# A change to a kernel

A Trainium2 kernel in Tile for eight cores. Each change is traced through the code before it is run; then its result is given, and at the end why.

## The inputs

From the reference program:

~~~python
kernel_name = 'mk_macaron_d2_jaxref_r4_27bbb6'
~~~

The reference program's inputs, by name, type and shape, before any split over the cores:

~~~text
L0_attn_x: bfloat16 [4, 1024, 256]
L0_attn_W: bfloat16 [32, 256]
L0_attn_b: bfloat16 [32]
L0_ffn_w_gate: bfloat16 [704, 256]
L0_ffn_w_up: bfloat16 [704, 256]
L0_ffn_w_down: bfloat16 [256, 704]
L1_attn_w_attn: bfloat16 [768, 256]
L1_attn_b_attn: bfloat16 [768]
L1_attn_w_proj: bfloat16 [256, 256]
L1_attn_b_proj: bfloat16 [256]
L1_ffn_gate_w: bfloat16 [256, 8]
L1_ffn_gate_b: bfloat16 [8]
L1_ffn_sw1: bfloat16 [1, 256, 512]
L1_ffn_sb1: bfloat16 [1, 512]
L1_ffn_sw2: bfloat16 [1, 256, 256]
L1_ffn_sb2: bfloat16 [1, 256]
L1_ffn_rw1: bfloat16 [8, 256, 512]
L1_ffn_rb1: bfloat16 [8, 512]
L1_ffn_rw2: bfloat16 [8, 256, 256]
L1_ffn_rb2: bfloat16 [8, 256]
~~~

## The kernel

This version passes the check below. Parts that the changes do not touch are left out, as marked.

~~~python
from contextlib import ExitStack
import numpy as np
import concourse.bass as bass
from concourse import mybir
from concourse.libnrt import (
    TRN2_NUM_CORES_PER_NODE,
    PhysicalAddress,
    get_dma_mask_from_physical,
    logical_to_physical_core_id,
)
BF = mybir.dt.bfloat16
F16 = mybir.dt.float16
F32 = mybir.dt.float32
I32 = mybir.dt.int32
AF = mybir.ActivationFunctionType
ALU = mybir.AluOpType
AX = mybir.AxisListType
NODE = TRN2_NUM_CORES_PER_NODE
GROUP = [list(range(8))]
BN = 44
WSC = 256.0
XSC = 16.0
HSC = 4.0
def input_shard_spec():
    return {
        "L0_attn_x": (("core_a", "core_b"), None, None),
        "L0_ffn_w_down": (("core_a", "core_b", "hbm"), None),
    }
def _arms():
    same = all(
        logical_to_physical_core_id(i, 0, trn_type="TRN2")
        == logical_to_physical_core_id(i, 1, trn_type="TRN2")
        for i in range(NODE)
    )
    return NODE if same else 4 * NODE
def _route(arm, rank):
    base = arm.logical - arm.logical % 8
    dst = logical_to_physical_core_id(base + rank, arm.node_id_4, trn_type="TRN2")
    pa = PhysicalAddress.from_phys(dst)
    mask = get_dma_mask_from_physical(int(arm) % NODE, dst)
    return pa, mask
def kernel(tc, ins, outs):
    nc = tc.nc
    with ExitStack() as st:
        _Kernel(tc, nc, ins, outs[0], st).run()
class _Kernel:
    def __init__(self, tc, nc, ins, out, st):
        self.rot = 0
        self.ps = None
        self.tc, self.nc, self.ins, self.out = tc, nc, ins, out
        self.keep = st.enter_context(tc.tile_pool(name="keep", bufs=1))
        self.st = st
        self.dram = st.enter_context(tc.tile_pool(name="dr", bufs=1, space=bass.MemoryType.DRAM))
    def weave(self, tasks):
        done, live = set(), [list(t) for t in tasks]
        while live:
            for t in list(live):
                if not set(t[2]) <= done:
                    continue
                if t[3] > 0:
                    t[3] -= 1
                    continue
                try:
                    next(t[1])
                except StopIteration:
                    live.remove(t)
                    done.add(t[0])
    def big(self, name="big"):
        return self.psum.tile([128, 2, 512], F32, name=name, tag="big", bufs=2)
    def cv(self, name="cv"):
        return self.psum.tile([128, 2, 512], F32, name=name, tag="cv", bufs=1)
    def any3(self, name):
        self.rot = (self.rot + 1) % 3
        return self.cv(name) if self.rot == 2 else self.big(name)
    def sm(self, shape=(128, 512), dt=F32, name="sm"):
        return self.psum.tile(list(shape), dt, name=name, tag="sm", bufs=self.nsm)
    def w(self, shape, dt, tag, bufs=2):
        return self.work.tile(list(shape), dt, name=tag, tag=tag, bufs=bufs)
    def k(self, shape, dt, name):
        return self.keep.tile(list(shape), dt, name=name)
    def phase(self, name):
        s = ExitStack()
        self.kp = s.enter_context(self.tc.tile_pool(name="kp" + name, bufs=1, reuse_waits="tile"))
        self.work = s.enter_context(self.tc.tile_pool(name="wk" + name, bufs=2, reuse_waits="tile"))
        return s
    def banks(self, name, nsm):
        if self.ps is not None:
            self.ps.close()
        self.nsm = nsm
        self.ps = ExitStack()
        self.psum = self.ps.enter_context(self.tc.tile_pool(
            name="ps" + name, bufs=2, space=bass.MemoryType.PSUM, reuse_waits="tile"))
    def one(self, name):
        return self.psum.tile([128, 512], F32, name=name, tag="one", bufs=2)
    def kk(self, shape, dt, name):
        return self.kp.tile(list(shape), dt, name=name)
    def load(self):
        nc, ins = self.nc, self.ins
        warm = self.warm = self.k([1, 8], F32, "warm")
        nc.vector.memset(warm[:], 0.0)
        nc.scalar.activation(warm[:], warm[:], AF.Silu)
        pid = nc.sync.partition_id()
        par = pid % 2
        self.parreg = par
        x = ins["L0_attn_x"]
        self.xin = self.kk([128, 4, 256], BF, "xin")
        wg = ins["L0_ffn_w_gate"][:, :].rearrange("(b j) k -> j b k", j=16)
        wu = ins["L0_ffn_w_up"][:, :].rearrange("(b j) k -> j b k", j=16)
        self.wgu_raw = self.kk([88, 2, 256], BF, "wgu_raw")
        for m, src in enumerate((wg, wu)):
            for i in range(2):
                nc.sync.dma_start(
                    out=self.wgu_raw[i * 44:(i + 1) * 44, m, :],
                    in_=src[bass.ds(pid * 2 + i, 1), :, :].rearrange("o b k -> (o b) k"),
                )
        self.wd_raw = self.kk([128, 176], BF, "wd_raw")
        for a in range(4):
            nc.scalar.dma_start(
                out=self.wd_raw[a * 32:(a + 1) * 32, :],
                in_=ins["L0_ffn_w_down"][:, a * 176:(a + 1) * 176],
            )
        nc.sync.dma_start(
            out=self.xin[:, 0:2, :], in_=x[0, bass.ds(par * 256, 256), :].rearrange("(t p) c -> p t c", p=128)
        )
        nc.sync.dma_start(
            out=self.xin[:, 2:4, :], in_=x[0, bass.ds(768 - par * 256, 256), :].rearrange("(t p) c -> p t c", p=128)
        )
        ident = np.eye(128, dtype=np.float32)
        kk = np.arange(128)[:, None]
        qq = np.arange(128)[None, :]
        mask = ((kk <= qq) & ~((qq % 2 == 1) & (kk == qq - 1))).astype(np.float32)
        flags = np.zeros((2, 128, 4), np.float32)
        for p in range(2):
            flags[p, :, 0] = p
            flags[p, :, 1] = 1 - p
        sel = np.zeros((128, 1024), np.float32)
        for e in range(8):
            sel[e, e * 128:(e + 1) * 128] = 1
        bones = np.zeros((128, 4), np.float32)
        for h in range(4):
            bones[h * 32:h * 32 + 16, h] = 1
        tab = nc.inline_tensor(np.concatenate([ident, mask, bones], 1), name="tab_const")
        ftab = nc.inline_tensor(flags, name="flag_const")
        stab = nc.inline_tensor(sel[:8], name="sel_const")
        tabs = self.k([128, 260], F32, "tabs")
        nc.scalar.dma_start(out=tabs[:], in_=tab[:, :])
        self.flags = self.k([128, 4], F32, "flags")
        nc.sync.dma_start(
            out=self.flags[:], in_=ftab[bass.ds(par, 1), :, :].rearrange("o p c -> (o p) c")
        )
        self.par, self.npar = self.flags[:, 0:1], self.flags[:, 1:2]
        self.idf = tabs[:, 0:128]
        self.id16 = self.k([128, 128], F16, "id16")
        self.idb = self.k([128, 128], BF, "idb")
        self.mask = self.k([128, 128], BF, "mask")
        self.bones = self.k([128, 4], BF, "bones")
        nc.vector.tensor_copy(self.id16[:], tabs[:, 0:128])
        nc.gpsimd.tensor_copy(self.idb[:], tabs[:, 0:128])
        nc.gpsimd.tensor_copy(self.mask[:], tabs[:, 128:256])
        nc.gpsimd.tensor_copy(self.bones[:], tabs[:, 256:260])
        self.ones = self.k([1, 512], BF, "ones")
        nc.vector.memset(self.ones[:], 1.0)
        self.zmat = self.k([128, 128], BF, "zmat")
        nc.vector.memset(self.zmat[:], 0.0)
        self.zrow = self.zmat[0:1, :]
        self.nhalf = self.k([128, 8], F32, "nhalf")
        nc.vector.memset(self.nhalf[:], -0.5)
        self.sel = self.k([8, 8, 128], F16, "sel")
        nc.gpsimd.dma_start(out=self.sel[:].rearrange("p a b -> p (a b)"), in_=stab[:, :])
        self.cw_raw = self.kk([32, 256], BF, "cw_raw")
        nc.scalar.dma_start(out=self.cw_raw[:], in_=ins["L0_attn_W"][:, :])
        self.cb = self.k([1, 32], BF, "cb")
        nc.scalar.dma_start(out=self.cb[:], in_=ins["L0_attn_b"][:].unsqueeze(0))
        self.gw = self.k([128, 2, 8], BF, "gw")
        nc.scalar.dma_start(out=self.gw[:], in_=ins["L1_ffn_gate_w"][:, :].rearrange("(c p) e -> p c e", p=128))
        self.gb = self.k([1, 8], BF, "gb")
        nc.scalar.dma_start(out=self.gb[:], in_=ins["L1_ffn_gate_b"][:].unsqueeze(0))
        self.b1_raw = self.k([36, 128], BF, "b1_raw")
        nc.scalar.dma_start(out=self.b1_raw[0:32, :], in_=ins["L1_ffn_rb1"][:, :].rearrange("e (m f) -> (e m) f", f=128))
# ... lines 180 to 185 left out
        ba = ins["L1_attn_b_attn"]
        nc.sync.dma_start(
            out=self.bpad[:, :, :, 0:16],
            in_=ba[0:512].rearrange("(o g h d) -> o g h d", o=1, g=8, h=4),
        )
        self.bv = self.k([128, 2], BF, "bv")
        nc.sync.dma_start(out=self.bv[:], in_=ba[512:768].rearrange("(c p) -> p c", p=128))
        self.bp = self.k([1, 256], BF, "bp")
        nc.sync.dma_start(out=self.bp[:], in_=ins["L1_attn_b_proj"][:].unsqueeze(0))
        zero = self.kk([128, 324], F16, "zero")
        nc.vector.memset(zero[:], 0.0)
        self.band = []
        for t in range(2):
            b = self.dram.tile([2, 20736], F16, name=f"band{t}")
# ... lines 200 to 202 left out
    def load_late(self):
# ... lines 204 to 206 left out
        self.w2 = self.k([128, 9, 2, 256], BF, "w2")
        nc.gpsimd.tensor_copy(self.w1[0:1, :, 0, 0:1], gate.unsqueeze(1).to_broadcast([1, 9, 1]))
        nc.gpsimd.tensor_copy(self.w2[0:1, :, 0, 0:1], gate.unsqueeze(1).to_broadcast([1, 9, 1]))
        for e in (8, 0, 1, 2, 3, 4, 5, 6, 7):
            r1 = ins["L1_ffn_rw1"][e] if e < 8 else ins["L1_ffn_sw1"][0]
            r2 = ins["L1_ffn_rw2"][e] if e < 8 else ins["L1_ffn_sw2"][0]
            nc.sync.dma_start(out=self.w1[:, e, :, :], in_=r1.rearrange("(c p) f -> p c f", p=128))
            nc.sync.dma_start(out=self.w2[:, e, :, :], in_=r2.rearrange("(c p) f -> p c f", p=128))
        self.wa_raw = self.k([128, 6, 256], BF, "wa_raw")
        nc.gpsimd.tensor_copy(self.wa_raw[0:1, 0, 0:1], gate)
        nc.sync.dma_start(out=self.wa_raw[:], in_=ins["L1_attn_w_attn"][:, :].rearrange("(n p) c -> p n c", p=128))
        self.wp_raw = self.k([128, 2, 256], BF, "wp_raw")
        nc.gpsimd.tensor_copy(self.wp_raw[0:1, 0, 0:1], gate)
        nc.sync.dma_start(out=self.wp_raw[:], in_=ins["L1_attn_w_proj"][:, :].rearrange("(n p) c -> p n c", p=128))
    def ln_stats(self, srcs):
        nc = self.nc
        n = len(srcs)
        mv = self.w([128, n, 2], F32, f"lnmv{n}", 3)
        for i, s in enumerate(srcs):
            st = self.w([128, 6], F32, "lnst", 4)
            nc.vector.bn_stats(st[:], s)
            nc.vector.bn_aggr(mv[:, i], st[:])
        ve = self.w([128, n], F32, f"lnve{n}", 3)
        rs = self.w([128, n], F32, f"lnrs{n}", 3)
        nb = self.w([128, n], F32, f"lnnb{n}", 3)
        nc.gpsimd.tensor_scalar(ve[:], mv[:, :, 1], 1e-5, None, ALU.add)
        nc.gpsimd.tensor_tensor(rs[:], ve[:], self.nhalf[:, 0:n], ALU.pow)
        nc.vector.scalar_tensor_tensor(nb[:], mv[:, :, 0], -1.0, rs[:], ALU.mult, ALU.mult)
        return [(rs[:, i:i + 1], nb[:, i:i + 1]) for i in range(n)]
    def apply(self, dst, src, sb):
        self.nc.scalar.activation(dst, src, AF.Identity, scale=sb[0], bias=sb[1])
    def exp01(self, dst, src, shape):
        nc = self.nc
        t = self.w(shape, F32, f"ex_t{shape[1]}")
        d = self.w(shape, F32, f"ex_d{shape[1]}")
        nc.scalar.activation(t[:], src, AF.Tanh, scale=0.5)
        nc.vector.tensor_scalar(d[:], t[:], -1.0, 1.0, ALU.mult, ALU.add)
        nc.vector.reciprocal(d[:], d[:])
        nc.vector.scalar_tensor_tensor(dst, t[:], 1.0, d[:], ALU.add, ALU.mult)
    def quant(self, src, p, nb, out, tag, floor=1e-12, sc=1.0, nudge=False, veng=None, oeng=None, nt=1):
        nc = self.nc
        veng, oeng = veng or nc.vector, oeng or nc.vector
        def bc(a):
            return a.unsqueeze(1).to_broadcast([p, 16, nb])
        am = self.w([128, nb], F32, tag + "am", 4)
        s = self.w([128, nb], F32, tag + "s", 4)
# ... lines 253 to 256 left out
        nc.vector.tensor_scalar(s[:p], am[:p], 1.0 / 6.0, floor, ALU.mult, ALU.max)
        nc.vector.reciprocal(rs[:p], s[:p])
        if nudge:
            nc.vector.tensor_scalar(rs[:p], rs[:p], 1.0 - 2.0**-14, None, ALU.mult)
        n = 16 * nb
        def qt(dt, tg, bufs=2):
            if n <= 256:
                t = self.w([128, 256], dt, tg + "s", bufs)[:, 0:n]
            else:
                t = self.w([128, 704], dt, tg, bufs)[:, 0:n]
            return t.rearrange("p (a b) -> p a b", b=nb)
# ... lines 268 to 280 left out
        def split(a):
            return a if nt == 1 else a.rearrange("p j (t b) -> p j t b", t=nt)
        oeng.tensor_tensor(out, split(q[:p]), split(bc(sh[:p])), ALU.mult)
        yield
# ... lines 285 to 336 left out
    def ffn_in(self, src, res):
# ... lines 338 to 342 left out
        xq = self.w([128, 16, 16], F16, "fxq", 3)
        yield from self.quant(xn[:], 128, 16, xq[:], "xq", sc=XSC, veng=nc.gpsimd)
        pt = self.sm((128, 2, 128), F16, "fxt")
        for kc in range(2):
# ... lines 347 to 352 left out
    def ffn_out(self, res, src, dst):
# ... lines 354 to 373 left out
        yield from self.quant(
            h[:], 128, BN, hq[:], "hq", floor=1e-12 * WSC * XSC, sc=HSC / (WSC * XSC),
            veng=nc.gpsimd, oeng=nc.gpsimd,
        )
        hqf = hq[:].rearrange("p j b -> p (j b)")
# ... lines 379 to 386 left out
        wd = self.wdn[:].rearrange("p r (c d) -> p r c d", c=6)
        po = self.sm((128, 256), F32, "fo")
        for c in range(6):
            w = min(128, 704 - c * 128)
            nc.tensor.matmul(
                po[:].rearrange("p (r d) -> p r d", r=8), ht[0:w, c, :], wd[0:w, :, c, :],
                start=c == 0, stop=c == 5,
            )
        nc.vector.scalar_tensor_tensor(dst, po[:], 0.5 / (WSC * HSC), src, ALU.mult, ALU.add)
    def ffn(self, src, dst):
        res = []
        yield from self.ffn_in(src, res)
        yield
        yield from self.ffn_out(res, src, dst)
    def conv_setup(self):
        nc = self.nc
        pt = self.sm((128, 2, 32), BF, "cwt")
        for kc in range(2):
            nc.tensor.transpose(pt[:, kc, :], self.cw_raw[:, kc * 128:(kc + 1) * 128], self.idb[0:32, 0:32])
        self.cwT = self.k([128, 2, 32], BF, "cwT")
        nc.vector.tensor_copy(self.cwT[:], pt[:])
        self.cxn = self.kk([128, 4, 256], F16, "cxn")
        self.halo = self.kk([32, 2, 256], F16, "halo")
    def conv_ln(self, t):
        (sb,) = self.ln_stats([self.res[:, t, :]])
        self.apply(self.cxn[:, t, :], self.res[:, t, :], sb)
        yield
    def halo_swap(self, half):
# ... lines 415 to 426 left out
        if half:
            nc.vector.tensor_scalar(halo, got[:], self.par[0:32], None, ALU.mult)
        else:
            nc.vector.tensor_scalar(halo, got[:], self.npar[0:32], None, ALU.mult)
            nc.vector.scalar_tensor_tensor(halo, self.cxn[0:32, 2, :], self.par[0:32], halo, ALU.mult, ALU.add)
    def conv(self, half):
# ... lines 433 to 438 left out
                nc.tensor.transpose(pt[:, i, kc, :], xn[:, t, kc * 128:(kc + 1) * 128], self.id16[:])
        xT = self.w([128, 2, 2, 128], F16, "cxT")
        nc.scalar.copy(xT[:], pt[:])
        yield
        pl = self.sm((128, 2, 32), F32, "cpl")[:]
        for i in range(2):
            for kc in range(2):
                nc.tensor.matmul(pl[:, i, :], xT[:, i, kc, :], self.cwT[:, kc, :], start=kc == 0, stop=False)
            nc.tensor.matmul(pl[:, i, :], self.ones[:, 0:128], self.cb[:], start=False, stop=True)
        mx = self.w([128, 2], F32, "cmx")
        nc.vector.tensor_reduce(mx[:], pl, op=ALU.max, axis=AX.X)
        lg = self.w([128, 2, 32], F32, "clg")
        nc.vector.tensor_tensor(lg[:], pl, mx[:].unsqueeze(2).to_broadcast([128, 2, 32]), ALU.subtract)
        ex = self.w([128, 2, 32], F32, "cex")
        self.exp01(ex[:].rearrange("p t k -> p (t k)"), lg[:].rearrange("p t k -> p (t k)"), [128, 64])
        yield
        sm = self.w([128, 2], F32, "csm")
        nc.vector.tensor_reduce(sm[:], ex[:], op=ALU.add, axis=AX.X)
        rc = self.w([128, 2], F32, "crc")
        nc.vector.reciprocal(rc[:], sm[:])
        wt = self.w([128, 2, 32], F16, "cw")
        nc.vector.tensor_tensor(wt[:], ex[:], rc[:].unsqueeze(2).to_broadcast([128, 2, 32]), ALU.mult)
        b = self.band[half]
        nc.sync.dma_start(out=b[:, 0:128 * 161].rearrange("t (l c) -> l t c", c=161)[:, :, 0:32], in_=wt[:])
        yield
        bd = self.w([128, 2, 160], F16, "cband")
        nc.sync.dma_start(out=bd[:], in_=b[:, 0:128 * 160].rearrange("t (l c) -> l t c", c=160))
        yield
        yield
        pt = self.sm((128, 2, 2, 128), F16, "cbt")
        bT = self.w([128, 2, 2, 128], F16, "cbT")
        for i in range(2):
            nc.tensor.transpose(pt[:, i, 0, :], bd[:, i, 0:128], self.id16[:])
            nc.tensor.transpose(pt[0:32, i, 1, :], bd[:, i, 128:160], self.id16[:])
        nc.scalar.copy(bT[:, :, 0, :], pt[:, :, 0, :])
        nc.vector.tensor_copy(bT[0:32, :, 1, :], pt[0:32, :, 1, :])
        yield
        for i, t in enumerate(ts):
            po = self.sm((128, 256), F32, "cpo")
            nxt = self.halo[:, half, :] if i else xn[0:32, t + 1, :]
            nc.tensor.matmul(po[:], bT[:, i, 0, :], xn[:, t, :], start=True, stop=False)
            nc.tensor.matmul(po[:], bT[0:32, i, 1, :], nxt, start=False, stop=True)
            nc.vector.tensor_tensor(self.res[:, t, :], po[:], self.res[:, t, :], ALU.add)
    def moe_setup(self):
        nc = self.nc
        pt = self.sm((128, 36), BF, "b1t")
        nc.tensor.transpose(pt[:], self.b1_raw[:], self.idb[0:36, 0:36])
        self.b1 = self.k([128, 36], F32, "b1")
        nc.vector.tensor_copy(self.b1[:], pt[:])
    def idle(self, dst, n, fresh=False):
        for _ in range(n):
            self.nc.tensor.matmul(dst, self.zmat[:], self.w1[:, 8, 0, :], start=fresh, stop=fresh)
    def route_tile(self, src, i, xT, lg, pl=None, acc=None):
        nc = self.nc
        (sb,) = self.ln_stats([src])
        xf = self.w([128, 256], F32, "mxf")
        self.apply(xf[:], src, sb)
        if pl is None and i >= 2:
            self.idle(self.sm((128, 512), F32, "mid")[:], 4, True)
        yield
        xh = self.w([128, 2, 256], F16, "mxh")
        nc.vector.tensor_copy(xh[:, 0, :], xf[:])
        nc.vector.tensor_tensor(xh[:, 1, :], xf[:], xh[:, 0, :], ALU.subtract)
        yield
        if pl is None:
            pt = self.sm((128, 2, 2, 128), F16, "mtt")
        else:
            pt = self.big("mtt")[:].bitcast(F16)[:, 0, 0:512].rearrange("p (i c t) -> p i c t", i=2, c=2)
        for k in range(2):
            for kc in range(2):
                nc.tensor.transpose(pt[:, k, kc, :], xh[:, k, kc * 128:(kc + 1) * 128], self.id16[:])
        xl = self.w([128, 2, 128], F16, "mxl")
        nc.scalar.copy(xT[:, :, i * 128:(i + 1) * 128], pt[:, 0])
        nc.scalar.copy(xl[:], pt[:, 1])
        if pl is None and i >= 2:
            self.idle(self.sm((128, 512), F32, "mid")[:], 4, True)
        if acc is not None:
            self.idle(acc[0][:].rearrange("p a b -> p (a b)"), 3)
        yield
        po = self.sm((128, 8), F32, "mpl")[:] if pl is None else pl[:, i]
        for kc in range(2):
            nc.tensor.matmul(po, xT[:, kc, i * 128:(i + 1) * 128], self.gw[:, kc, :], start=kc == 0, stop=False)
            nc.tensor.matmul(po, xl[:, kc, :], self.gw[:, kc, :], start=False, stop=False)
        nc.tensor.matmul(po, self.ones[:, 0:128], self.gb[:], start=False, stop=True)
        if pl is None:
            nc.vector.tensor_copy(lg[:, i], po)
    def route_w(self, lg, n):
        nc = self.nc
        po = nc.gpsimd
        top = self.w([128, 4, 8], F32, "mtop")[:, 0:n]
        for i in range(n):
            nc.vector.max(top[:, i], lg[:, i])
        ls = self.w([128, 4, 8], F32, "mls")[:, 0:n]
        nc.vector.tensor_tensor(ls, lg, top[:, :, 0:1].to_broadcast([128, n, 8]), ALU.subtract)
        th = self.w([128, 4, 8], F32, "mth")[:, 0:n]
        nc.scalar.activation(th, ls, AF.Tanh, scale=0.5)
        cwm = self.w([128, 4, 8], F32, "mcwm")[:, 0:n]
        nc.vector.tensor_tensor(cwm, lg, top[:, :, 1:2].to_broadcast([128, n, 8]), ALU.is_ge)
        de = self.w([128, 4, 8], F32, "mde")[:, 0:n]
        po.tensor_scalar(de, th, -1.0, 1.0, ALU.mult, ALU.add)
        nu = self.w([128, 4, 8], F32, "mnu")[:, 0:n]
        po.tensor_scalar(nu, th, 1.0, None, ALU.add)
        nc.vector.reciprocal(de, de)
        ex = self.w([128, 4, 8], F32, "mex")[:, 0:n]
        po.tensor_tensor(ex, nu, de, ALU.mult)
        sm = self.w([128, 4, 4], F32, "msm")[:, 0:n]
        po.tensor_tensor(sm, ex[:, :, 0:4], ex[:, :, 4:8], ALU.add)
        po.tensor_tensor(sm[:, :, 0:2], sm[:, :, 0:2], sm[:, :, 2:4], ALU.add)
        po.tensor_tensor(sm[:, :, 0:1], sm[:, :, 0:1], sm[:, :, 1:2], ALU.add)
        rc = self.w([128, 4, 1], F32, "mrc")[:, 0:n]
        nc.vector.reciprocal(rc, sm[:, :, 0:1])
        po.tensor_tensor(cwm, cwm, ex, ALU.mult)
        cw = self.w([128, 4, 8], F16, "mcw")[:, 0:n]
        po.tensor_tensor(cw, cwm, rc.to_broadcast([128, n, 8]), ALU.mult)
        return cw
    def moe(self, ts, src, dst, routed=None, first=None):
        nc = self.nc
        n = len(ts)
        N = n * 128
        xT, lg = routed or (self.w([128, 2, 512], F16, "mxT", 2)[:], self.w([128, 4, 8], F32, "mlg")[:])
        cwT = self.w([9, 512], F16, "mcwT", 2)[:, 0:N]
        nc.gpsimd.memset(cwT, 1.0)
        acc = []
        def clear():
            a = self.sm((128, 2, 256), F32, "macc")
            nc.tensor.matmul(a[:].rearrange("p a b -> p (a b)"), self.zrow, self.ones[:], start=True, stop=False)
            acc.append(a)
        if routed:
            clear()
            clear()
        else:
            pl = self.cv("mt")[:, 1, 0:32].rearrange("p (t e) -> p t e", t=4)
            rt = [self.route_tile(src[:, t, :], i, xT, None, pl, acc) for i, t in enumerate(ts)]
            first(ts[0])
            first(ts[1])
            next(rt[0])
            first(ts[2])
            next(rt[1])
            next(rt[0])
            first(ts[3])
            clear()
            next(rt[2])
            next(rt[1])
            next(rt[0])
            next(rt[3])
            next(rt[2])
            next(rt[1])
            next(rt[0], None)
            clear()
            next(rt[3])
            next(rt[2])
            next(rt[1], None)
            next(rt[3])
            next(rt[2], None)
            next(rt[3], None)
            nc.vector.tensor_copy(lg, pl)
        cw = self.route_w(lg, n)
        cbs = self.w([128, 8, 512], F16, "mcbs", 1)
        hid, hss = {}, {}
        def gate_up(e, j):
            if j == 0:
                hss[e] = self.w([128, 2, 512], F16, "mhs8", 1) if e == 8 else self.w([128, 2, 512], F16, "mhs", 4)
            ps = self.any3("mab")
            for m in range(2):
                f0 = m * 256 + j * 128
                for kc in range(2):
                    nc.tensor.matmul(
                        ps[:, m, 0:N], self.w1[:, e, kc, f0:f0 + 128], xT[:, kc, :], start=kc == 0, stop=kc == 1
                    )
            sa = self.w([128, 512], F32, "msa", 4)[:, 0:N]
            h = hss[e][:, j, 0:N] if e == 8 else self.w([128, 512], F32, "mh", 6)[:, 0:N]
            nc.scalar.activation(sa, ps[:, 0, 0:N], AF.Silu, bias=self.b1[:, e * 4 + j:e * 4 + j + 1])
            nc.vector.scalar_tensor_tensor(
                h, ps[:, 1, 0:N], self.b1[:, e * 4 + 2 + j:e * 4 + 3 + j], sa, ALU.add, ALU.mult
            )
            hid[e, j] = h
        def mul(e, j):
            eng = nc.vector if (e, j) == (7, 1) else nc.gpsimd
            eng.tensor_tensor(hss[e][:, j, 0:N], hid[e, j], cbs[:, e, 0:N], ALU.mult)
        def spread(g):
            pb = self.any3("mcb")
            for i in range(2):
                nc.tensor.matmul(pb[:, i, 0:N], self.sel[:, 2 * g + i, :], cwT[0:8, :], start=True, stop=True)
            nc.scalar.copy(cbs[:, 2 * g:2 * g + 2, 0:N], pb[:, :, 0:N])
        def down(e):
            for i, j in ([(i, j) for j in range(2) for i in range(n)] if e == 7 else
                         [(i, j) for i in range(n) for j in range(2)]):
                nc.tensor.matmul(
                    acc[i // 2][:, i % 2, :], hss[e][:, j, i * 128:(i + 1) * 128], self.w2[:, e, j, :],
                    start=False, stop=e == 7 and i % 2 == 1 and j == 1,
                )
        def b2():
            for i in range(n):
                nc.tensor.matmul(
                    acc[i // 2][:, i % 2, :], cwT[:, i * 128:(i + 1) * 128], self.b2[:], start=False, stop=False,
                )
        for e in (8, 0, 1):
            gate_up(e, 0)
            gate_up(e, 1)
        pc = self.any3("mct")[:].bitcast(F16)[0:8, 0, 0:n * 128]
        for i in range(n):
            nc.tensor.transpose(pc[:, i * 128:(i + 1) * 128], cw[:, i], self.id16[:])
        nc.scalar.copy(cwT[0:8], pc)
        gate_up(2, 0)
        spread(0)
        for e in range(2):
            mul(e, 0)
            mul(e, 1)
        spread(1)
        mul(2, 0)
        down(0)
        gate_up(2, 1)
        mul(2, 1)
        for e in range(3, 8):
            if e % 2 == 0:
                spread(e // 2)
            gate_up(e, 0)
            mul(e, 0)
            down(e - 2)
            gate_up(e, 1)
            mul(e, 1)
        down(6)
        b2()
        down(8)
        down(7)
        for i, t in enumerate(ts):
            nc.vector.scalar_tensor_tensor(
                dst[:, t, :], acc[i // 2][:, i % 2, :], 0.5, src[:, t, :], ALU.mult, ALU.add
            )
    def attn_setup(self):
        nc = self.nc
        self.wqk = self.k([128, 2, 8, 128], BF, "wqk")
        nc.gpsimd.memset(self.wqk[:], 0.0)
        self.wv = self.k([128, 2, 256], BF, "wv")
        self.wp = self.k([128, 2, 256], BF, "wp")
        for kc in range(2):
            for i in range(3):
                pt = self.sm((128, 2, 128), BF, "wat")
                for s in range(2):
                    nc.tensor.transpose(pt[:, s, :], self.wa_raw[:, 2 * i + s, kc * 128:(kc + 1) * 128], self.idb[:])
                if i < 2:
                    for s in range(2):
                        nc.vector.tensor_copy(
                            self.wqk[:, kc, i * 4 + 2 * s:i * 4 + 2 * s + 2, :].rearrange("p g (h d) -> p (g h) d", d=32)[:, :, 0:16],
                            pt[:, s, :].rearrange("p (h d) -> p h d", d=16),
                        )
                else:
                    nc.vector.tensor_copy(self.wv[:, kc, :], pt[:].rearrange("p a b -> p (a b)"))
            pt = self.sm((128, 2, 128), BF, "wat")
            for s in range(2):
                nc.tensor.transpose(pt[:, s, :], self.wp_raw[:, s, kc * 128:(kc + 1) * 128], self.idb[:])
            nc.vector.tensor_copy(self.wp[:, kc, :], pt[:].rearrange("p a b -> p (a b)"))
        self.vaf = self.k([128, 2176], BF, "va")
        nc.gpsimd.memset(self.vaf[:].bitcast(I32), 0x3F803F80)
        self.va = self.vaf[:].rearrange("p (a b c) -> p a b c", a=8, b=16)
        pt = self.sm((128, 8), F32, "wab")
        for g in range(8):
# ... lines 696 to 700 left out
        bvb = self.k([128, 2, 128], BF, "bvb")
        nc.vector.tensor_copy(bvb[:], self.bv[:].unsqueeze(2).to_broadcast([128, 2, 128]))
        po = self.sm((128, 256), F32, "wpb")
        nc.tensor.matmul(po[:], self.ones[:, 0:128], self.bp[:], start=True, stop=False)
        for kc in range(2):
            nc.tensor.matmul(po[:], bvb[:, kc, :], self.wp[:, kc, :], start=False, stop=kc == 1)
        self.bpb = self.k([128, 256], F32, "bpb")
        nc.vector.tensor_copy(self.bpb[:], po[:])
    def proj_qk(self, dst, g8, xT, n, scalar=False):
        nc = self.nc
        ps = self.one("qk")
        for kc in range(2):
            nc.tensor.matmul(ps[:, 0:n], self.wqk[:, kc, g8, :], xT[:, kc, :], start=kc == 0, stop=kc == 1)
        if not scalar:
            nc.vector.tensor_scalar(dst, ps[:, 0:n], self.bqk[:, g8:g8 + 1], None, ALU.add)
        else:
            nc.scalar.activation(dst, ps[:, 0:n], AF.Identity, bias=self.bqk[:, g8:g8 + 1])
    def proj_v(self, slot, xT):
        nc = self.nc
        ps = self.one("v")
        for kc in range(2):
            nc.tensor.matmul(ps[:, 0:256], xT[:, kc, :], self.wv[:, kc, :], start=kc == 0, stop=kc == 1)
        nc.vector.tensor_copy(self.va[:, slot, :, 0:16], ps[:, 0:256].rearrange("p (h d) -> p h d", d=16))
    def attention(self):
# ... lines 725 to 727 left out
        for t in (2, 3, 0, 1):
# ... lines 729 to 731 left out
            for _ in range(4):
                nc.tensor.matmul(hot[:], self.zmat[:], self.w1[:, 8, 0, :], start=True, stop=True)
            pt = self.sm((128, 2, 128), F16, "axt")
            for kc in range(2):
# ... lines 736 to 755 left out
        def own(g):
            self.proj_qk(q[:, g, :], g, xT[:], 512, True)
            self.proj_qk(kx[:, g, 0:512], 4 + g, xT[:], 512)
            nc.vector.tensor_tensor(sq[:, g], q[:, g, :], q[:, g, :], ALU.mult)
            nc.vector.tensor_tensor(sq[:, 4 + g], kx[:, g, 0:512], kx[:, g, 0:512], ALU.mult)
        def other(g):
            self.proj_qk(kx[:, g, 512:1024], 4 + g, pk[:], 512)
            nc.vector.tensor_tensor(sq[:, 8 + g], kx[:, g, 512:1024], kx[:, g, 512:1024], ALU.mult)
        def blend():
            tmp = self.w([128, 2, 256], F16, "atmp", 1)
            nc.vector.tensor_copy(pk[:, :, 0:256], peer[:, :, 0:256])
            nc.vector.tensor_scalar(tmp[:], peer[:, :, 0:256], self.par, None, ALU.mult)
            nc.vector.scalar_tensor_tensor(
                pk[:, :, 256:512], peer[:, :, 256:512], self.npar, tmp[:], ALU.mult, ALU.add
            )
        y = self.kk([128, 4, 4, 4, 16], F16, "ay")
        for t in range(4):
            nc.gpsimd.tensor_tensor(self.res[:, t, :], self.res[:, t, :], self.bpb[:], ALU.add)
        slots = (
            (qs, 0, 0, 0, True),
# ... lines 776 to 782 left out
        def open_group(g):
            yp = self.sm((128, 6, 4, 17), F32, "yp")
            nc.tensor.matmul(
                yp[:].rearrange("p t h d -> p (t h d)"), self.zrow, self.ones[:, 0:408], start=True, stop=False
            )
            yps[g] = yp
        def score(g, which):
            yp = yps[g]
            for si in which:
                qt, q0, k0, yt, diag = slots[si]
                for hp in range(2):
                    ps = self.big("s")
                    for i in range(2):
# ... lines 796 to 800 left out
                        if diag:
# ... lines 802 to 804 left out
                            )
                        else:
                            nc.tensor.matmul(
                                ps[:, i, 256:512], kx[r:r + 32, g, k0 + 128:k0 + 256],
                                qt[r:r + 32, g, q0:q0 + 256], start=True, stop=True,
                            )
                    n = 384 if diag else 512
                    p = self.w([128, 2, 512], BF, "ap", 6)
                    nc.scalar.activation(p[:, :, 0:n], ps[:, :, 0:n], AF.Exp, scale=0.25)
                    self.lastp = p
                    if diag:
                        pm = p[:].rearrange("p h (b q) -> p h b q", q=128)[:, :, 0:3:2, :]
                        mb = self.mask[:].unsqueeze(1).to_broadcast([128, 2, 128])
                        for i in range(2):
                            nc.vector.tensor_tensor(pm[:, i], pm[:, i], mb, ALU.mult)
                    later.append((yp, p, g, hp, si))
                    if len(later) > 2:
                        weigh(*later.pop(0))
                    yield
        def weigh(yp, p, g, hp, si):
            _, _, k0, yt, diag = slots[si]
            if True:
                if True:
                    for i in range(2):
                        h = hp * 2 + i
                        parts = ((0, 0, 0), (0, 1, 128), (1, 1, 256)) if diag else (
                            (0, 0, 0), (0, 1, 128), (1, 0, 256), (1, 1, 384))
                        for kt, qi, c in parts:
                            fin = si == 4 and h == 3 and kt == 1 and qi == 1
                            nc.tensor.matmul(
                                yp[:, yt + qi, h, :], p[:, i, c:c + 128], self.va[:, k0 // 128 + kt, g * 4 + h, :],
                                start=False, stop=fin,
                            )
        def flush():
            while later:
                weigh(*later.pop(0))
        def close(g):
            flush()
            yp = yps[g]
            yc = self.w([128, 4, 4, 17], F32, "yc")
            yx = self.w([128, 2, 4, 17], F32, "yx")
            nc.vector.tensor_copy(yx[:], yp[:, 4:6])
            nc.vector.scalar_tensor_tensor(yc[:, 0:2], yx[:], self.par, yp[:, 0:2], ALU.mult, ALU.add)
            nc.vector.scalar_tensor_tensor(yc[:, 2:4], yx[:], self.npar, yp[:, 2:4], ALU.mult, ALU.add)
            rc = self.w([128, 4, 4], F32, "yrc")
            nc.vector.reciprocal(rc[:], yc[:, :, :, 16])
            nc.vector.tensor_tensor(
                y[:, :, g], yc[:, :, :, 0:16], rc[:].unsqueeze(3).to_broadcast([128, 4, 4, 16]), ALU.mult
            )
        for g in range(4):
# ... lines 855 to 890 left out
        def run(g, which, per):
            for _ in score(g, which):
                for _ in range(per):
                    next(sd, None)
        def reach(mark):
            for m in sd:
                if m == mark:
                    return
# ... lines 899 to 921 left out
    def attn_out(self, y, t):
        nc = self.nc
        pt = self.sm((128, 2, 128), F16, "yt")
        yf = y[:, t].rearrange("p g h d -> p (g h d)")
        for kc in range(2):
            nc.tensor.transpose(pt[:, kc, :], yf[:, kc * 128:(kc + 1) * 128], self.id16[:])
        yT = self.w([128, 2, 128], F16, "yT")
        nc.scalar.copy(yT[:], pt[:])
        po = self.sm((128, 256), F32, "ypo")
        for kc in range(2):
            nc.tensor.matmul(po[:], yT[:, kc, :], self.wp[:, kc, :], start=kc == 0, stop=kc == 1)
        nc.vector.tensor_tensor(self.res2[:, t, :], po[:], self.res[:, t, :], ALU.add)
    def guard(self, qs, ks, bad):
        nc = self.nc
        gp = self.one("gd")
        nq = len(qs) * 16
        for i, a in enumerate(qs + ks):
            for t in range(4):
# ... lines 940 to 944 left out
        nc.vector.tensor_reduce(mx[:, 0:1], gp[:, 0:nq], op=ALU.max, axis=AX.X)
        nc.vector.tensor_reduce(mx[:, 1:2], gp[:, nq:nq + 16 * len(ks)], op=ALU.max, axis=AX.X)
        yield
        for i in range(2):
# ... lines 949 to 963 left out
    def safe_attention(self, q, kx, y):
# ... lines 965 to 968 left out
        for p in range(2):
# ... lines 970 to 972 left out
            vis[p, 256:512, 512:768] = True
            vis[p, (256 if p == 0 else 0):(512 if p == 0 else 256), 768:1024] = True
        table = nc.inline_tensor(
            np.where(vis, 0, -1e30).astype(np.float32).reshape(1024, 1024), name="vis_const")
        with self.tc.For_i(0, 4) as t:
            mk = self.w([128, 1024], F32, "zmask", 1)
            nc.sync.dma_start(out=mk[:], in_=table[bass.ds(self.parreg * 512 + t * 128, 128), :])
            qt = self.w([128, 4, 128], F16, "zq", 1)
            nc.vector.tensor_copy(qt[:], q[:, :, bass.ds(t * 128, 128)])
            for h in range(16):
# ... lines 983 to 987 left out
                        start=True, stop=True,
                    )
                sc = self.w([128, 1024], F32, "zsc", 1)
                nc.vector.tensor_tensor(sc[:], ps[:].rearrange("p a b -> p (a b)"), mk[:], ALU.add)
                mx = self.w([128, 1], F32, "zmx", 2)
                nc.vector.tensor_reduce(mx[:], sc[:], op=ALU.max, axis=AX.X)
                nc.vector.tensor_scalar(mx[:], mx[:], -0.25, None, ALU.mult)
                p = self.w([128, 1024], BF, "zp", 1)
                nc.scalar.activation(p[:], sc[:], AF.Exp, scale=0.25, bias=mx[:])
                pt = self.sm((128, 8, 128), BF, "zpt")
                for c in range(8):
                    nc.tensor.transpose(pt[:, c, :], p[:, c * 128:(c + 1) * 128], self.idb[:])
                pT = self.w([128, 8, 128], BF, "zpT", 1)
                nc.vector.tensor_copy(pT[:], pt[:])
                yp = self.sm((128, 17), F32, "zy")
                for c in range(8):
                    nc.tensor.matmul(yp[:], pT[:, c, :], self.va[:, c, h, :], start=c == 0, stop=c == 7)
                rc = self.w([128, 1], F32, "zrc", 2)
                nc.vector.reciprocal(rc[:], yp[:, 16:17])
                nc.vector.tensor_scalar(
                    y[:, bass.ds(t, 1), g, h % 4, :].rearrange("p o d -> p (o d)"), yp[:, 0:16], rc[:], None, ALU.mult
                )
    def run(self):
        nc, tc = self.nc, self.tc
        ph = self.phase("a")
        self.banks("a", 4)
        self.load()
        x, r = self.xin, self.res
        xa = [[] for _ in range(4)]
        self.weave([("w", self.ffn_weights(), (), 0), ("d", self.ffn_weights_down(), (), 1)]
                   + [(f"x{t}", self.ffn_in(x[:, t, :], xa[t]), (), 2 + i) for i, t in enumerate((2, 3, 0, 1))])
        self.load_late()
        self.conv_setup()
        def late():
            yield
            self.moe_setup()
            self.attn_setup()
        tasks = []
        for i, t in enumerate((2, 3, 0, 1)):
            tasks.append((f"f{t}", self.ffn_out(xa[t], x[:, t, :], r[:, t, :]), (), (0, 1, 3, 4)[i]))
        for t in (2, 3, 0, 1):
            tasks.append((f"l{t}", self.conv_ln(t), (f"f{t}",), 0))
        tasks.append(("s1", self.halo_swap(1), ("l2",), 0))
        tasks.append(("c1", self.conv(1), ("l2", "l3", "s1"), 0))
        tasks.append(("s0", self.halo_swap(0), ("l0", "l2"), 0))
        tasks.append(("c0", self.conv(0), ("l0", "l1", "s0"), 0))
        for t in (2, 3, 0, 1):
            tasks.append((f"g{t}", self.ffn(r[:, t, :], r[:, t, :]), (f"c{t // 2}",), t % 2))
        tasks.append(("late", late(), ("c1",), 6))
        xT = self.k([128, 2, 512], F16, "m1x")
        lg = self.k([128, 4, 8], F32, "m1l")
        for i, t in enumerate((2, 3, 0, 1)):
            tasks.append((f"r{t}", self.route_tile(r[:, t, :], i, xT[:], lg[:]), (f"g{t}", "late"), 0))
        self.weave(tasks)
        ph.close()
        ph = self.phase("b")
        self.banks("b", 2)
        self.moe((2, 3, 0, 1), r, r, routed=(xT[:], lg[:]))
        self.banks("c", 2)
        self.res2 = self.kk([128, 4, 256], F32, "res2")
        self.attention()
        self.banks("d", 2)
        self.ob = self.kk([128, 4, 256], BF, "ob")
        gat = self.kk([128, 8, 4, 256], BF, "gat")
        nc.gpsimd.memset(gat[:].rearrange("p a b c -> p (a b c)").bitcast(F32), 0.0)
        self.moe((0, 1, 2, 3), self.res2, self.ob, first=lambda t: self.attn_out(self.y, t))
        flag = nc.values_load(self.bad[0:1, 0:1], min_val=0, max_val=1)
        with tc.If(flag != 0, preferred_fallthrough_block=False):
            self.safe_attention(self.q, self.kx, self.y)
            self.moe((0, 1, 2, 3), self.res2, self.ob, first=lambda t: self.attn_out(self.y, t))
        with tc.collective(replica_groups=GROUP, shared_outs=[gat[:]], sems=1, stream="fin") as cc:
            for arm in tc.SwitchCoreId([mybir.EngineType.Pool], n=_arms()):
                rank = arm.logical % 8
                pa, m = _route(arm, 0)
                cc.remote_dma(
                    gat[:, rank].rearrange("p a b -> p (a b)"), self.ob[:].rearrange("p a b -> p (a b)"),
                    remote_sem=cc.sems[0], pid=pa.pnc, routing_id=pa.rid, dma_engine_mask=m,
                )
                if rank == 0:
                    tot = 0
                    base = arm.logical - arm.logical % 8
                    me = int(arm) % NODE
                    for r in range(8):
                        src = logical_to_physical_core_id(base + r, arm.node_id_4, trn_type="TRN2")
                        tot += bin(get_dma_mask_from_physical(src, me)).count("1")
                    cc.wait_inc(cc.sems[0], tot, acquire=[gat[:]])
        for r in range(8):
            b, par = r // 2, r % 2
            for half, start in ((0, par * 256), (1, 768 - par * 256)):
                eng = nc.sync if half == 0 else nc.scalar
                eng.dma_start(
                    out=self.out[b, start:start + 256, :].rearrange("(t p) c -> p t c", p=128),
                    in_=gat[:, r, half * 2:half * 2 + 2, :],
                )
        self.ps.close()
        ph.close()
~~~

## The check

Each version is built for the chip and then run in the instruction-level simulator with its race detector on. The run must end, and the outputs must be finite and agree with the reference within bounds. A version can fail by a data race, a semaphore race, a deadlock, NaN or inf, wrong values, a read of memory that it has not written, or a refusal by the build. The simulator fills memory that was never written with NaN and refuses most reads of bytes that still belong to an earlier tile. Tile gives a tile its slot at its first write; tiles of one tag take their slots in the order in which the code first writes them, while other ready work may be reordered; a deadlock over slots is found when the kernel is built.

## Change 1, to the kernel above

~~~diff
--- before.py
+++ after.py
@@ -96,6 +96,8 @@
         return self.kp.tile(list(shape), dt, name=name)
     def load(self):
         nc, ins = self.nc, self.ins
+        self.minus1 = self.k([128, 4, 8], F32, "minus1")
+        nc.gpsimd.memset(self.minus1[:], -1.0)
         warm = self.warm = self.k([1, 8], F32, "warm")
         nc.vector.memset(warm[:], 0.0)
         nc.scalar.activation(warm[:], warm[:], AF.Silu)
@@ -493,7 +495,7 @@
         (sb,) = self.ln_stats([src])
         xf = self.w([128, 256], F32, "mxf")
         self.apply(xf[:], src, sb)
-        if pl is None and i >= 2:
+        if pl is None and i == 3:
             self.idle(self.sm((128, 512), F32, "mid")[:], 4, True)
         yield
         xh = self.w([128, 2, 256], F16, "mxh")
@@ -510,7 +512,7 @@
         xl = self.w([128, 2, 128], F16, "mxl")
         nc.scalar.copy(xT[:, :, i * 128:(i + 1) * 128], pt[:, 0])
         nc.scalar.copy(xl[:], pt[:, 1])
-        if pl is None and i >= 2:
+        if pl is None and i == 3:
             self.idle(self.sm((128, 512), F32, "mid")[:], 4, True)
         if acc is not None:
             self.idle(acc[0][:].rearrange("p a b -> p (a b)"), 3)
@@ -538,7 +540,7 @@
         po.tensor_scalar(de, th, -1.0, 1.0, ALU.mult, ALU.add)
         nu = self.w([128, 4, 8], F32, "mnu")[:, 0:n]
         po.tensor_scalar(nu, th, 1.0, None, ALU.add)
-        nc.vector.reciprocal(de, de)
+        po.tensor_tensor(de, de, self.minus1[:, 0:n], ALU.pow)
         ex = self.w([128, 4, 8], F32, "mex")[:, 0:n]
         po.tensor_tensor(ex, nu, de, ALU.mult)
         sm = self.w([128, 4, 4], F32, "msm")[:, 0:n]
@@ -546,7 +548,7 @@
         po.tensor_tensor(sm[:, :, 0:2], sm[:, :, 0:2], sm[:, :, 2:4], ALU.add)
         po.tensor_tensor(sm[:, :, 0:1], sm[:, :, 0:1], sm[:, :, 1:2], ALU.add)
         rc = self.w([128, 4, 1], F32, "mrc")[:, 0:n]
-        nc.vector.reciprocal(rc, sm[:, :, 0:1])
+        po.tensor_tensor(rc, sm[:, :, 0:1], self.minus1[:, 0:n, 0:1], ALU.pow)
         po.tensor_tensor(cwm, cwm, ex, ALU.mult)
         cw = self.w([128, 4, 8], F16, "mcw")[:, 0:n]
         po.tensor_tensor(cw, cwm, rc.to_broadcast([128, n, 8]), ALU.mult)
@@ -563,10 +565,7 @@
             a = self.sm((128, 2, 256), F32, "macc")
             nc.tensor.matmul(a[:].rearrange("p a b -> p (a b)"), self.zrow, self.ones[:], start=True, stop=False)
             acc.append(a)
-        if routed:
-            clear()
-            clear()
-        else:
+        if not routed:
             pl = self.cv("mt")[:, 1, 0:32].rearrange("p (t e) -> p t e", t=4)
             rt = [self.route_tile(src[:, t, :], i, xT, None, pl, acc) for i, t in enumerate(ts)]
             first(ts[0])
@@ -635,6 +634,8 @@
         for e in (8, 0, 1):
             gate_up(e, 0)
             gate_up(e, 1)
+        while len(acc) < 2:
+            clear()
         pc = self.any3("mct")[:].bitcast(F16)[0:8, 0, 0:n * 128]
         for i in range(n):
             nc.tensor.transpose(pc[:, i * 128:(i + 1) * 128], cw[:, i], self.id16[:])
@@ -1042,14 +1043,17 @@
         ph.close()
         ph = self.phase("b")
         self.banks("b", 2)
+        gat = self.kk([128, 8, 4, 256], BF, "gat")
+        nc.sync.dma_start(
+            out=gat[:].rearrange("p a b c -> p (a b c)").bitcast(F16).rearrange("p (n z) -> p n z", z=128),
+            in_=self.zmat[:].unsqueeze(1).to_broadcast([128, 64, 128]),
+        )
         self.moe((2, 3, 0, 1), r, r, routed=(xT[:], lg[:]))
         self.banks("c", 2)
         self.res2 = self.kk([128, 4, 256], F32, "res2")
         self.attention()
         self.banks("d", 2)
         self.ob = self.kk([128, 4, 256], BF, "ob")
-        gat = self.kk([128, 8, 4, 256], BF, "gat")
-        nc.gpsimd.memset(gat[:].rearrange("p a b c -> p (a b c)").bitcast(F32), 0.0)
         self.moe((0, 1, 2, 3), self.res2, self.ob, first=lambda t: self.attn_out(self.y, t))
         flag = nc.values_load(self.bad[0:1, 0:1], min_val=0, max_val=1)
         with tc.If(flag != 0, preferred_fallthrough_block=False):
~~~

### Trace

1. The hunks, in order.
- `load`: a new keep tile `minus1`, [128, 4, 8] F32, 128 bytes per partition, written by a gpsimd memset of -1.0.
- `route_tile`, twice: the `idle` fillers on `mid` tiles (PSUM tag `sm`) run only for `i == 3`, not for 2 and 3.
- `route_w`: `nc.vector.reciprocal(de, de)` becomes a gpsimd `ALU.pow` against `self.minus1[:, 0:n]`, in place.
- `route_w`: the reciprocal of the sum becomes a gpsimd pow into `rc`, with `self.minus1[:, 0:n, 0:1]`.
- `moe`: the routed branch no longer calls `clear()` twice; `while len(acc) < 2: clear()` comes after the six `gate_up` calls. This touches PSUM tag `sm`, name `macc`.
- `run`: `gat` is made before the first `moe` and zeroed by a DMA on `nc.sync` from `self.zmat`; the old gpsimd memset is gone.

2. `minus1`: who writes it, and is that before the reads? `nc.gpsimd.memset(self.minus1[:], -1.0)` is the first thing `load` does, and it covers all 32 elements of each partition. The reads come in `route_w`, in phase b. Writer and readers all use the attribute `self.minus1`, and Tile records the read-after-write. The tile lives in `keep`, which stays open to the end, and it adds only 128 bytes. Closed by the memset line.

3. The pow operands. In both calls `n = len(ts) = 4`. `de` is `mde` [128, 4, 8] F32 and `minus1[:, 0:4]` is [128, 4, 8] F32, so the shapes match. `rc` is [128, 4, 1], `sm[:, :, 0:1]` is [128, 4, 1], and `minus1[:, 0:4, 0:1]` is [128, 4, 1]. All of these are SBUF work or keep tiles, so the rule that GpSimd cannot touch PSUM is not met. `ALU.pow` on gpsimd with a tensor exponent already stands in `ln_stats` (`nc.gpsimd.tensor_tensor(rs[:], ve[:], self.nhalf[:, 0:n], ALU.pow)`).
Is the base ever zero or negative? `ls` is at most 0, so `th` lies in [-1, 0] and `de = 1 - th` lies in [1, 2]. The sum holds ex = 1 for the top expert plus non-negative terms, so it is at least 1. No NaN arises. In place, output and first input coincide element for element.

4. Order on gpsimd in `route_w`. The neighbours of the new pow are `po.tensor_scalar(nu, ...)` before and `po.tensor_tensor(ex, nu, de, ALU.mult)` after. Each core owns the same 16 partitions in all of them, and no operand crosses partitions. Tile tracks `de` and `rc` in any case. The wait on vector for the reciprocal goes away together with the reciprocal, and the consumers now depend on the gpsimd writer.

5. Fillers in `route_tile`. For i = 2 the `mid` matmuls vanish, and nothing reads `mid`. For i = 3 they stay, with `start=fresh, stop=fresh` true. Values are untouched. The removed tiles only shorten the `sm` sequence.

6. `clear()` in the routed call. Does anything use `acc` before the new place? `acc` is read in `down` and `b2`, and in `route_tile` through the `acc` list, which is passed only under `if not routed`. In the routed call the order is gate_up(8,0), (8,1), (0,0), (0,1), (1,0), (1,1); acc length 0, clear, length 1, clear, length 2, stop. Then come `mct`, `spread(0)`, the `mul` calls and `spread(1)`, and the first use is `down(0)`. Both zeroing matmuls with `start=True` precede it in code order and write the same tiles, so Tile's dependencies hold that order.

7. Slots for it. Pool `b` has `nsm` = 2, and two `macc` tiles are the only `sm` tiles of the routed moe, so no third one waits. The banks are big 2 x 2, cv 2 and sm 2, which makes 8. `gate_up` rotates through `any3` as before and does not depend on `acc`.
In the unrouted call `clear()` has run twice before `cw = self.route_w(lg, n)`, so the `while` runs zero times. The first of those still precedes the stage that executes `self.idle(acc[0]...)`: rt[0] gets next once, then again, then `clear()`, and its third next reaches the idle. Unchanged.

8. `gat` placement. The tile is 8 x 4 x 256 x 2 = 16384 bytes in `kp` of phase b, the same pool that held it before, so the pool's set of tiles is the same. Every byte is still to be covered: 64 x 128 = 8192 two-byte elements against 8 x 4 x 256 = 8192. The counts agree. The later collective writes `gat`, and the out-DMAs read it after `acquire=[gat[:]]`.

9. The operands of the new DMA. The destination is `gat[:].rearrange(...).bitcast(F16).rearrange("p (n z) -> p n z", z=128)`, so its access dtype is float16. The source is `self.zmat[:].unsqueeze(1).to_broadcast([128, 64, 128])`, where `self.zmat = self.k([128, 128], BF, "zmat")`: bfloat16. The issuing engine is `nc.sync`.
Are these the same dtype? `BF = mybir.dt.bfloat16` and `F16 = mybir.dt.float16`, so they differ although both are two bytes wide. No bitcast is applied to `zmat`. The Trainium skill's page "DMA: Bandwidth & Descriptors" defines a cast during DMA as source dtype different from destination dtype, ties it to SWDGE (GpSimd) only, and says this is enforced at build time. A DMA from sync is HWDGE.

10. Does any line make that cast harmless? The value is zero in either format, but the rule goes by the dtypes, not by the bits. The printed code keeps to the rule elsewhere: `self.sel` is F16, loaded from the F32 table `stab`, and that DMA is issued as `nc.gpsimd.dma_start`. The F16 band DMAs on sync pair F16 `b` with F16 `wt` and `bd`. The stride-0 broadcast on the source side is legal, since a source may repeat. Nothing removes the mismatch, so the instruction is a casting DMA on a queue that cannot cast.

11. Weighing. The pow changes, the fillers, the moved clears and the relocation of `gat` all close. The bf16-to-float16 DMA on `nc.sync` is met while the kernel is being built, on every schedule, before any simulation. The forecast is that the build will refuse the kernel at that `dma_start`.

Verdict before the run: the build refuses it (chance of passing: 6 in 100).

### Result

The version was refused by the build.

~~~text
ValueError: only gpsimd can initiate dmas that cast (dtypes that differ, or float32r to float32r), but attempted to cast in_=AP(tensor=Tile(name='zmat_142', shape=VecI64([128, 128]), dtype=dt.bfloat16, base_partition=0, manual_sbuf_range=None, manual_base_name=None, donated_from=None), offset=0, ap=[[128, 128], [0, 64], [1, 128]], const_val=None, runtime_checks=(), dep_tracking_offset=None) to out=AP(tensor=Tile(name='gat_3421', shape=VecI64([128, 8, 4, 256]), dtype=dt.float16, base_partition=0, manual_sbuf_range=None, manual_base_name=None, donated_from=None), offset=0, ap=[[8192, 128], [128, 64], [1, 128]], const_val=None, runtime_checks=(), dep_tracking_offset=None)
~~~

## Trying a fix

Steps 9 and 10 found this fault. The message's in_ is `zmat_142`, bfloat16, with pattern [0, 64], [1, 128]; its out is `gat_3421`, viewed as float16 by `.bitcast(F16)`, issued from `nc.sync`. A repair has to give both sides one dtype; `gat` is BF already, so dropping the bitcast does it.

~~~diff
--- before.py
+++ after.py
@@ -1046,5 +1046,5 @@
         gat = self.kk([128, 8, 4, 256], BF, "gat")
         nc.sync.dma_start(
-            out=gat[:].rearrange("p a b c -> p (a b c)").bitcast(F16).rearrange("p (n z) -> p n z", z=128),
+            out=gat[:].rearrange("p a b c -> p (a b c)").rearrange("p (n z) -> p n z", z=128),
             in_=self.zmat[:].unsqueeze(1).to_broadcast([128, 64, 128]),
         )
~~~

Without the bitcast both sides are bfloat16, so the DMA no longer casts and may stay on `nc.sync`. The view still covers 64 x 128 = 8192 elements per partition. The remaining risks are those the refusal hid: space in phase b, the moved `clear()` calls, and the order of the peers' remote writes after the zeroing. The counts of the trace speak for a pass. Chance of passing: 88 in 100.

The patched version passed the check.

The run confirms that the build accepts the DMA and that the version passes the check; it was not run on a chip. The patch cures the fault and gives up no part of the change. The pow calls, moved `clear()` and fillers were not tested alone. "A repair has to give both sides one dtype" is too strong: the message's rule also leaves open issuing the cast from gpsimd.

## Why change 1 failed

The rule that decides is that only a DMA issued from gpsimd may cast, and that the dtypes of the two access patterns, not the element width or the value moved, say whether it casts. The Trainium skill's page "DMA: Bandwidth & Descriptors" states it as enforced at build time. Before the change, `gat` was zeroed by `nc.gpsimd.memset` with the constant 0.0, so there was no source tensor whose dtype could differ.

On a chip. The build refuses this version, so no program exists and nothing reaches a chip.

The trace in hindsight. The forecast was right, and by the true cause. Step 9 decided it by setting the two dtypes beside the issuing engine; step 10 rightly refused to let the zero value excuse the mismatch. Step 6's list of the users of `acc` leaves out the closing loop of `moe`, which reads `acc` after `down(7)` and so after both `clear()` calls. Recounted: `minus1` is 4 x 8 x 4 = 128 bytes per partition, `gat` is 16384 bytes per partition, and the element counts on both sides are 8192 per partition. The pass of the patched version shows that the pow operands, the deferred `clear()`, the fillers and the early placement of `gat` together meet the check, though no run tested one of them alone.

To carry over. When a DMA is added or moved onto the sync or scalar queue, compare the dtype of both access patterns after every `bitcast`, not just the element width; equal-sized types such as bfloat16 and float16 still count as a cast, which only gpsimd may issue.
